# A change to a kernel

A Trainium2 kernel in raw Bass. Each change is traced through the code before it is run; then its result is given, and at the end why.

## The inputs

The reference program's inputs, by name, type and shape:

~~~text
x: float32 [4, 1024, 256]
ctx_1024: float32 [4, 77, 256]
L0_xattn_Wq: float32 [256, 256]
L0_xattn_Wk: float32 [256, 256]
L0_xattn_Wv: float32 [256, 256]
L0_xattn_Wp: float32 [256, 256]
L0_ffn_router_w: float32 [8, 256]
L0_ffn_w1: float32 [8, 256, 1024]
L0_ffn_w2: float32 [8, 1024, 256]
L1_xattn_Wv: float32 [16, 16]
L1_xattn_Wk: float32 [16, 16]
L1_xattn_Wq: float32 [16, 16]
L1_xattn_Wo: float32 [256, 256]
L1_xattn_bo: float32 [256]
L1_ffn_U1: float32 [256, 64]
L1_ffn_V1: float32 [64, 1024]
L1_ffn_b1: float32 [1024]
L1_ffn_U2: float32 [1024, 64]
L1_ffn_V2: float32 [64, 256]
L1_ffn_b2: float32 [256]
~~~

## The kernel

This version passes the check below. Parts that the changes do not touch are left out, as marked.

~~~python
import numpy as np
import concourse.bass as bass
from concourse import mybir
from contextlib import ExitStack
F32 = mybir.dt.float32
F16 = mybir.dt.float16
BF16 = mybir.dt.bfloat16
I32 = mybir.dt.int32
ACT = mybir.ActivationFunctionType
ALU = mybir.AluOpType
AX = mybir.AxisListType
ds = bass.ds
P = 128
B, S, D = 4, 1024, 256
KEYS = 77
HEADS = 16
HD = D // HEADS
NT = B * S // P
TB = S // P
DC = D // P
# ... lines 21 to 24 left out
E, HID = 8, 1024
SLOTS = 256
FULL = 2 * B * S // SLOTS
ET = FULL + E - 1
HALFT = 2 * FULL + E - 1
WSCALE = 64.0
# ... lines 31 to 35 left out
CC = {}
# ... lines 37 to 80 left out
def flat(i, n):
    return slice(i * n, (i + 1) * n)
def after(eng, sem, value):
    if isinstance(value, int) and value <= 0:
        return
    eng.wait_ge(sem, value)
def apart(eng, sem, value, passed):
    eng.wait_ge(sem, value)
    if not isinstance(value, int):
        eng.sem_inc(passed, 1)
class Place:
# ... lines 92 to 97 left out
    def sem(self, name):
        return self.ctx.enter_context(self.nc.semaphore(name))
class Lent:
    def __init__(self, G, at):
        self.G, self.at = G, at
# ... lines 103 to 114 left out
def prepare(nc, A, G):
    with ExitStack() as ctx:
        L, Q = Place(nc, ctx), Lent(G, 0)
# ... lines 118 to 136 left out
        bank = ctx.enter_context(nc.psum_tensor("prep_ps", [P, 8, 512], F32))
        s_in, s_const, s_w, s_lw = L.sem("p_in"), L.sem("p_const"), L.sem("p_w"), L.sem("p_lw")
        s_pe, s_act, s_dve, s_v = L.sem("p_pe"), L.sem("p_act"), L.sem("p_dve"), L.sem("p_v")
        s_k, s_kc, s_wo, s_copies, s_rows, s_mean = (
            L.sem(f"p_{n}") for n in ("k", "kc", "wo", "copies", "rows", "mean"))
        ident = G["const"][:, CC["ident"][0]:CC["ident"][1]]
        blocks = G["const"][:, CC["blocks"][0]:CC["blocks"][1]]
        rows = G["const"][:, CC["rows"][0]:CC["rows"][1]]
# ... lines 145 to 165 left out
        with nc.Block() as block:
# ... lines 167 to 304 left out
            def _(dve):
# ... lines 306 to 309 left out
                nc.vector.tensor_copy(w1r[:, 3, :, :], ident[0:HD, 0:HD][:, None, :].broadcast_to([HD, 8, HD])).then_inc(s_k, 1)
# ... lines 311 to 360 left out
def expert_chunk(A, ch):
# ... lines 362 to 365 left out
    return A["L0_ffn_w2"].rearrange("e r d -> (e r) d")[at:at + HID // 2, :].rearrange("(m p) d -> p m d", p=P)
def natural(x, n, a):
    rows = x.rearrange("b (g t j a r) d -> b g r j a t d", g=2, t=32, j=2, a=4, r=2)
    return rows[n // TB, n // 4 % 2, n % 4 // 2, n % 2, a, :, :]
def staged(w, ch):
    return w if ch % 4 < DC else w.rearrange("p (m d) -> p m d", d=D)
def high_of(G, ch):
    return G["experts"][:, ch * 2 * HID:ch * 2 * HID + HID]
def low_of(G, ch):
    return G["experts"][:, ch * 2 * HID + HID:(ch + 1) * 2 * HID]
# ... lines 376 to 381 left out
def attend_first(nc, A, G):
# ... lines 383 to 385 left out
    with ExitStack() as ctx:
        L = Place(nc, ctx)
        Q = G["lent"]
        x, w, xT, qhi, qhT, bd, prob = (G[n] for n in ("x", "w", "xT", "qhi", "qhT", "bd", "prob"))
# ... lines 390 to 407 left out
        w2_in = [L.sem(f"w2_in{i}_0") for i in range(2)]
# ... lines 409 to 415 left out
        xr_in, stored = ([L.sem(f"{n}{i}_0") for i in range(2)] for n in ("xr_in", "stored"))
        ch, var_ok, rstd_ok, rows_done, xT_ok, q_done, qhi_ok, hi2_ok, qlo_ok, lx_ok, lx_out, lx_in = (
            L.sem(f"{n}_0") for n in ("ch", "var_ok", "rstd_ok", "rows_done", "xT_ok", "q_done", "qhi_ok", "hi2_ok",
                                      "qlo_ok", "lx_ok", "lx_out", "lx_in"))
        qh_done, qhT_ok, bd_ok, s_done, max_ok, qT_done, qT_ok, sT_done, exp_ok = (
            L.sem(f"{n}_0") for n in ("qh_done", "qhT_ok", "bd_ok", "s_done", "max_ok", "qT_done", "qT_ok",
                                      "sT_done", "exp_ok"))
        v_ok, v_done, oe_ok, o_done, rec_ok, o_ok, oT_done, oT_ok, pr_done, x1_ok = (
            L.sem(f"{n}_0") for n in ("v_ok", "v_done", "oe_ok", "o_done", "rec_ok", "o_ok", "oT_done", "oT_ok", "pr_done",
                                      "x1_ok"))
        ch1, var1_ok, rstd1_ok, xn_ok, lo_ok, ve_ok, ve1_ok, whi_ok, wlo_ok = (
            L.sem(f"{n}_0") for n in ("ch1", "var1_ok", "rstd1_ok", "xn_ok", "lo_ok", "ve_ok", "ve1_ok", "whi_ok", "wlo_ok"))
        ident = G["const"][:, CC["ident"][0]:CC["ident"][1]]
# ... lines 429 to 432 left out
        with nc.Block() as block:
            @block.sync
            def _(sp):
                def rows(g):
                    after(sp, rows_done, 4 * (g - 1))
                    after(sp, var_ok, 4 * (g - 1))
                    load_rows(sp, A, G, g)
                def residual(g, r):
                    after(sp, x1_ok, 4 * (g - 1) + 2 * r + 2)
                    rows = A["x"].rearrange("b (g t j a r) d -> b g r a t j d", g=2, t=32, j=2, a=4, r=2)
                    for a in range(4):
                        sp.dma_start(xr[flat(a, 32), flat(r, 2), :], rows[g // 2, g % 2, r, a, :, :, :]).then_inc(xr_in[r], 16)
# ... lines 445 to 452 left out
                def logits_out(g):
                    rows = A["lx"].rearrange("(b v q a t) e -> b a q t v e", b=B, v=4, q=4, a=2)
                    sp.wait_ge(lx_ok, 4 * g + 4)
                    for q in range(4):
                        sp.dma_start(rows[g // 2, g % 2, q, :, :, :], lx[flat(q, 32), flat(g, 4), :]).then_inc(lx_out, 16)
                def logits_back(g):
                    rows = A["lx"].rearrange("(b g t j a r) e -> b g a t j (r e)", b=B, g=2, t=32, j=2, a=4)
                    sp.wait_ge(lx_out, 64 * (2 * (g // 2) + 2))
                    for a in range(4):
                        sp.dma_start(G["lx"][flat(a, 32), flat(g, 4), :].rearrange("p (j r) e -> p j (r e)", j=2),
                                     rows[g // 2, g % 2, a, :, :, :]).then_inc(lx_in, 16)
                def store(i):
                    for ok, name, rows in ((x1_ok, "x1", x1), (xn_ok, "xh", xn)):
                        sp.wait_ge(ok, 2 * i + 2)
                        sp.dma_start(A[name][flat(i, 2 * P), :].rearrange("(n p) d -> p n d", p=P),
                                     rows[:, flat(i % 2, 2), :]).then_inc(stored[i % 2], 16)
                loads = {max(k - 2, -5): [] for k in CONVERT}
                for k, c in CONVERT.items():
                    if c >= 2:
                        loads[max(k - 2, -5)].append(c)
                for k in STEPS:
                    for c in loads.get(k, []):
                        weights(c)
                    if k % 4 == 1 and tile(k + 7):
                        rows((k + 7) // 4)
# ... lines 478 to 500 left out
            def _(pool):
                def diagonal(f, i):
                    b, heads = f // 8, ds((4 * (f % 4) + 2 * i) * KEYS, 2 * KEYS)
# ... lines 504 to 542 left out
            def _(pe):
                mm = nc.tensor.matmul
                def heads_out(n, k):
# ... lines 546 to 551 left out
                    for hq in range(4):
                        last = nc.tensor.transpose(v_bank(n)[:, flat(hq, P)], oTu[:, (4 * g + hq) % 8, flat(n % 4, P)], ident)
                    last.then_inc(o_done, 1)
                def scores_by_key(k, qh):
# ... lines 556 to 560 left out
                    for q2 in range(2):
                        q = 2 * qh + q2
                        for r in range(2):
                            last = mm(sT_ps[0:KEYS, r, flat(q2, 256)],
                                      G["kcat"][0][flat(r, HR), g // 2, ds((4 * hq + q) * KEYS, KEYS)],
# ... lines 566 to 594 left out
                def heads_transposed(n, k):
# ... lines 596 to 601 left out
                    for c in range(DC):
                        last = nc.tensor.transpose(t_bank(n)[:, flat(c, P)], o[:, n % 2, flat(c, P)], ident)
# ... lines 604 to 632 left out
                def rows_transposed(f, k):
# ... lines 634 to 637 left out
                    for c in range(DC):
                        last = nc.tensor.transpose(t_ps[:, flat(c, P)], x[:, f % 8, flat(c, P)], ident)
                    last.then_inc(rows_done, 1)
                def queries(f, k):
# ... lines 642 to 644 left out
                    for c in range(DC):
                        last = mm(q_ps[:, 0:D + E], xT[:, f % 2, flat(c, P)], G["wq0"][:, c, :], start=c == 0, stop=c == DC - 1)
# ... lines 647 to 681 left out
            def _(act):
# ... lines 683 to 686 left out
                def high(f):
# ... lines 688 to 692 left out
                    nc.scalar.activation(qhi[:, f % 2, :], q_ps[:, 0:D], ACT.Copy, scale=rstd[:, f % 4, :]).then_inc(qhi_ok, 1)
                def weights(c):
# ... lines 695 to 706 left out
                    nc.scalar.activation(high_of(G, c), staging(c), ACT.Copy, scale=WSCALE).then_inc(whi_ok, 1)
                def heads(n):
                    act.wait_ge(oT_done, n + 1)
                    after(act, pr_done, n - 1)
                    nc.scalar.activation(oT[:, n % 2, :], t_bank(n), ACT.Copy).then_inc(oT_ok, 1)
                act.wait_ge(v_ok, 1)
                for k in STEPS:
                    if tile(k + 4):
                        high(k + 4)
                    if tile(k + 3):
# ... lines 717 to 719 left out
                        nc.scalar.activation(qhT[:, f % 2, :, :], qh_ps.rearrange("p (c t) -> p c t", c=DC), ACT.Copy) \
# ... lines 721 to 723 left out
                    if tile(k + 5):
# ... lines 725 to 727 left out
                        nc.scalar.activation(xT[:, f % 2, :], t_ps[:, 0:D], ACT.Copy).then_inc(xT_ok, 1)
                    if k in CONVERT:
                        weights(CONVERT[k])
                    if tile(k - 1):
# ... lines 732 to 734 left out
                        nc.scalar.activation(oTu[:, n % 8, :], v_ps[:, :], ACT.Copy).then_inc(oe_ok, 1)
                    if tile(k - 5):
                        heads(k - 5)
                    if tile(k + 1):
# ... lines 739 to 741 left out
                        nc.scalar.activation(qT[:, f % 2, :, :], qT_ps[:, :].rearrange("p (j t) -> p j t", j=8), ACT.Copy) \
# ... lines 743 to 751 left out
            def _(dve):
                nc.vector.memset(qcat[:, :, :, :], 0.0)
                nc.vector.memset(v_ps[:, :], 0.0).then_inc(v_ok, 1)
                def low(f):
                    hi = qhi[:, f % 2, :].rearrange("p (h e) -> p h e", e=HD)
                    dve.wait_ge(qhi_ok, f + 1)
                    after(dve, qT_done, f - 3)
                    nc.vector.scalar_tensor_tensor(qcat[:, f % 4, :, HD:2 * HD],
                                                   q_ps[:, 0:D].rearrange("p (h e) -> p h e", e=HD), rstd[:, f % 4, :],
                                                   hi, ALU.mult, ALU.subtract).then_inc(qlo_ok, 1)
                    nc.vector.tensor_copy(lx[:, f, :], q_ps[:, D:D + E]).then_inc(lx_ok, 1)
                def statistics(row, i, st, m, sem, at, done):
                    nc.vector.bn_stats(st[:, i, :], row).then_inc(sem, 1)
                    dve.wait_ge(sem, at + 1)
# ... lines 766 to 789 left out
                def weights(c, part=slice(0, HID)):
                    dve.wait_ge(whi_ok, c + 1)
                    nc.vector.scalar_tensor_tensor(low_of(G, c)[:, part], staging(c)[:, part], WSCALE, high_of(G, c)[:, part],
                                                   ALU.mult, ALU.subtract).then_inc(wlo_ok, 2 * (part.stop - part.start) // HID)
                def normed_result(n):
                    dve.wait_ge(rstd1_ok, n + 1)
                    nc.vector.tensor_scalar(xn[:, n % 4, :], x1[:, n % 4, :], mv1[:, n % 4, 0:1], rstd1[:, n:n + 1],
                                            ALU.subtract, ALU.mult).then_inc(xn_ok, 1)
                for k in STEPS:
# ... lines 799 to 813 left out
                    if k in CONVERT:
                        weights(CONVERT[k], flat(0, HID // 2))
# ... lines 816 to 819 left out
                    if k in CONVERT:
                        weights(CONVERT[k], flat(1, HID // 2))
# ... lines 822 to 835 left out
def allocate(nc, ctx):
    L = Place(nc, ctx)
    keys = L.sb("keys", [P, 2, B, HK], F16)
    return {
        "keys": keys, "khi": [keys[:, 0, :, :]] * 2, "kcat": [keys[:, 1, :, :]], "klo1": keys[:, 1, :, :],
        "dve_passed": L.sem("dve_passed"), "pool_passed": L.sem("pool_passed"),
# ... lines 842 to 848 left out
        "tile_expert": L.sb("tile_expert", [1, ET], I32),
        "mrows16": L.sb("mrows16", [P, 4, KEYS], F16),
    }
def allocate_first(nc, ctx, G):
    L = Place(nc, ctx)
# ... lines 854 to 857 left out
    Q = G["lent"] = Lent(G, LENT_CHUNKS * 2 * HID)
    G["prob"] = Q.sb("prob_0", [KEYS, 2, 2, 2, 512])
    G["x"], G["xT"] = L.sb("x_0", [P, 8, D]), Q.sb("xT_0", [P, 2, D])
    G["qhi"], G["qhT"] = Q.sb("qhi_0", [P, 2, D], F16), Q.sb("qhT_0", [P, 2, DC, P], F16)
    G["bd"], G["w"] = Q.sb("bd_0", [P, 2, 4, 4, KEYS], F16), Q.sb("w_0", [P, 2, HID])
    G["x_in"], G["w_in"] = [L.sem(f"x_in{i}_0") for i in range(2)], [L.sem(f"w_in{i}_0") for i in range(2)]
def route(nc, A, G):
    Q = NT // 8
    with ExitStack() as ctx:
        L = Place(nc, ctx)
# ... lines 868 to 874 left out
        nb, ends, base, single, rest, last, split, jump = (
            L.sb(f"{n}_r", [P, E]) for n in ("nb", "ends", "base", "single", "rest", "last", "split", "jump"))
# ... lines 877 to 883 left out
        cmp_, cnt, found = L.sb("cmp_r", [1, ET, E]), L.sb("cnt_r", [1, ET]), L.sb("found_r", [1, ET])
# ... lines 885 to 891 left out
        w = L.sb("w_r", [P, WB, HID])
        w_in = [L.sem(f"w_in{i}_r") for i in range(WB)]
        whi_ok, wlo_ok = L.sem("whi_ok_r"), L.sem("wlo_ok_r")
        CHUNKS = 4 * E - FIRST_CHUNKS
        rank_ps, tot_ps, tab_ps = L.bank("rank_ps"), L.bank("tot_ps"), L.bank("tab_ps")
        ch, s_shift, s_exp, s_both, s_cnt, s_hot, s_ids, s_tile, s_tab = (
            L.sem(f"{n}_r") for n in ("ch", "shift", "exp", "both", "cnt", "hot", "ids", "tile", "tab"))
        col = lambda n: G["const"][:, CC[n][0]:CC[n][1]]
        with nc.Block() as block:
# ... lines 901 to 907 left out
            def _(act):
                def weights(c):
                    act.wait_ge(w_in[c % WB], 16 * (c // WB + 1))
                    nc.scalar.activation(high_of(G, FIRST_CHUNKS + c), w[:, c % WB, :], ACT.Copy, scale=WSCALE).then_inc(whi_ok, 1)
                act.wait_ge(s_shift, 1)
                nc.scalar.activation(ex[:, :, :], pr2[:, :, :], ACT.Exp).then_inc(s_exp, 1)
                nc.scalar.activation(tokenid[:, :], col("tokenid"), ACT.Copy).then_inc(s_ids, 1)
                nc.scalar.activation(rowid[:, :, :], col("rowid")[:, :, None].broadcast_to([P, P, 2 * Q]), ACT.Copy) \
                    .then_inc(s_ids, 1)
                nc.scalar.activation(halfid[:, :, :], col("halfid")[:, :, None].broadcast_to([P, HALFT, 2 * Q]), ACT.Copy) \
# ... lines 918 to 935 left out
            def _(dve):
# ... lines 937 to 941 left out
                def weights(c):
                    dve.wait_ge(whi_ok, c + 1)
                    nc.vector.scalar_tensor_tensor(low_of(G, FIRST_CHUNKS + c), w[:, c % WB, :], WSCALE,
                                                   high_of(G, FIRST_CHUNKS + c), ALU.mult, ALU.subtract).then_inc(wlo_ok, 1)
# ... lines 946 to 955 left out
                v.tensor_tensor(pr2[:, :, :], lg[:, :, :], wide(mx), ALU.subtract).then_inc(s_shift, 1)
# ... lines 957 to 994 left out
                link(v.tensor_scalar(front[:, :], ends[:, E - 1:E], float(FULL), None, ALU.max))
                link(v.scalar_tensor_tensor(rest[:, :], last[:, :], ends[:, E - 1:E], single[:, :], ALU.add, ALU.subtract))
                link(v.tensor_scalar(last[:, :], rest[:, :], front[:, :], None, ALU.add))
                link(v.scalar_tensor_tensor(last[:, :], rest[:, :], 2.0, last[:, :], ALU.mult, ALU.min))
                link(v.tensor_tensor(base[:, :], ends[:, :], nb[:, :], ALU.subtract))
                link(v.tensor_scalar(base[:, :], base[:, :], float(SLOTS), None, ALU.mult))
                link(v.tensor_scalar(split[:, :], nb[:, :], float(SLOTS), None, ALU.mult))
                link(v.scalar_tensor_tensor(jump[:, :], last[:, :], float(P), split[:, :], ALU.mult, ALU.subtract))
                link(v.tensor_tensor(jump[:, :], jump[:, :], base[:, :], ALU.subtract))
                link(v.tensor_tensor(pos[:, :, :], inc[:, :, :], tot[:, :, :], ALU.subtract))
# ... lines 1005 to 1029 left out
                    if q + 2 < CHUNKS:
                        weights(q + 2)
                unit1 = col("unit1")[0:1, :, None].broadcast_to([1, ET, E])
                link(v.tensor_scalar(ends[:, :], ends[:, :], 2.0, None, ALU.mult))
                link(v.scalar_tensor_tensor(last[:, :], last[:, :], 1.0, single[:, :], ALU.add, ALU.mult))
                link(v.tensor_tensor(cmp_[:, :, :], unit1, ends[0:1, None, :].broadcast_to([1, ET, E]), ALU.is_gt))
                link(v.tensor_reduce(cnt[:, :], cmp_[:, :, :], AX.X, ALU.add))
                link(v.tensor_tensor(cmp_[:, :, :], unit1, last[0:1, None, :].broadcast_to([1, ET, E]), ALU.is_equal))
                link(v.tensor_tensor(cmp_[:, :, :], cmp_[:, :, :], col("rank8")[0:1, None, :].broadcast_to([1, ET, E]), ALU.mult))
                link(v.tensor_reduce(found[:, :], cmp_[:, :, :], AX.X, ALU.add))
                link(v.tensor_tensor(cnt[:, :], cnt[:, :], found[:, :], ALU.subtract))
                link(v.tensor_scalar(cnt[:, :], cnt[:, :], float(E - 1), None, ALU.min))
                v.tensor_copy(G["tile_expert"][:, :], cnt[:, :])
                dve.wait_ge(s_tab, NT // Q)
                link(v.tensor_scalar(tab[:, :], tab_ps[:, 0:HALFT], float(HALF_S), None, ALU.add))
                v.tensor_copy(G["token"][:, :], tab[:, :])
def experts(nc, A, G):
    with ExitStack() as ctx:
        L = Place(nc, ctx)
        idx = L.sb("idx_e", [P, 2], I32)
        x = L.sb("x_e", [P, 2, D])
        xT = [L.sb(f"xT_e{i}", [P, DC, SLOTS], F16) for i in range(2)]
        h = L.sb("h_e", [P, 2, 2 * SLOTS])
        hh = [L.sb(f"hh_e{i}", [P, 2, 2 * SLOTS], F16) for i in range(2)]
        y = L.sb("y_e", [P, 2, D])
        xT_ps = L.bank("xT_ps_e")
        up_ps = [L.bank(f"up_ps{i}") for i in range(4)]
        y_ps = [L.bank(f"y_ps{i}") for i in range(2)]
        idx_ok, x_in, xT_done, xhi_ok, xlo_ok, up_done = (
            L.sem(f"{n}_e") for n in ("idx_ok", "x_in", "xT_done", "xhi_ok", "xlo_ok", "up_done"))
        gelu_ok, hhi_ok, hlo_ok, down_done, y_done, y_ok, y_out = (
            L.sem(f"{n}_e") for n in ("gelu_ok", "hhi_ok", "hlo_ok", "down_done", "y_done", "y_ok", "y_out"))
# ... lines 1062 to 1073 stand in the diff
        with nc.Block() as block:
            @block.gpsimd
            def _(pool):
                def step(k, more):
                    after(pool, xT_done, k)
                    nc.gpsimd.tensor_copy(idx[:, 0:width(k) // P], G["token"][:, ds(unit(k), width(k) // P)]).then_inc(idx_ok, 1)
                    apart(pool, idx_ok, k + 1, G["pool_passed"])
                    for n in range(width(k) // P):
                        pool.indirect_dma_start(out=x[:, n, :], out_offset=None, in_=A["xh"],
                                                in_offset=bass.IndirectOffsetOnAxis(ap=idx[:, n:n + 1], axis=0)) \
                            .then_inc(x_in, 16)
                def keys(n):
                    W = 8 * KEYS
                    nc.gpsimd.tensor_tensor(
                        G["keys"][:, :, :, :].rearrange("p a b n -> p (a b n)")[:, ds(n * W, W)].rearrange("p (j k) -> p j k", j=8),
                        G["kc"][:, :, :, :, :].rearrange("p a b c k -> p (a b c k)")[:, None, ds(n * KEYS, KEYS)]
                        .broadcast_to([P, 8, KEYS]), G["blocks16"][:, :, None].broadcast_to([P, 8, KEYS]), ALU.mult).then_inc(k1_ok, 1)
                KN = 2 * B * DC
                step(0, True)
                with pool.Fori(1, 1 + KN) as k:
                    step(k, True)
                    keys(k - 1)
                with pool.Fori(1 + KN, FULL) as k:
                    step(k, True)
                for k in range(FULL, ET):
                    step(k, k + 1 < ET)
                pool.wait_ge(k1_ok, KN)
            @block.sync
            def _(sp):
                def step(k, more):
                    sp.wait_ge(y_ok, unit(k) + width(k) // P)
# ... lines 1105 to 1110 stand in the diff
                mm = nc.tensor.matmul
                def transpose(k):
                    pe.wait_ge(x_in, 16 * (unit(k) + width(k) // P))
                    after(pe, xlo_ok, k)
                    for c in range(DC):
                        for n in range(width(k) // P):
                            last = nc.tensor.transpose(xT_ps[:, ds(c * SLOTS + n * P, P)], x[:, n, flat(c, P)], ident)
                    last.then_inc(xT_done, 1)
                def awake(count):
                    for i in range(count):
                        mm(up_ps[QS - 1][:, 0:SLOTS], G["ident16"][:, :], G["experts"][:, 0:SLOTS], start=True, stop=True)
                def place(k):
                    expert = pe.value_load(G["tile_expert"][0:1, ds(k, 1)], min_val=0, max_val=E - 1)
                    return pe.snap(expert * (8 * HID))
                def step(k):
                    more = k + 1 < ET
                    at, W_ = places[k], width(k)
                    W = G["experts"]
                    def up(q):
                        after(pe, gelu_ok, k * QS + q - 3)
                        for m in (2 * q, 2 * q + 1):
                            out = up_ps[q][:, flat(m % 2, W_)]
                            for c in range(DC):
                                w = [W[:, ds(at + (c * 2 * HID + half * HID + m * P), P)] for half in range(2)]
                                mm(out, w[0], xT[0][:, c, 0:W_], start=c == 0, stop=False)
                                mm(out, w[0], xT[1][:, c, 0:W_], start=False, stop=False)
                                last = mm(out, w[1], xT[0][:, c, 0:W_], start=False, stop=c == DC - 1)
                        last.then_inc(up_done, 1)
                    def down(q):
                        pe.wait_ge(hlo_ok, k * QS + q + 1)
                        if q == 0:
                            after(pe, y_ok, unit(k))
                        for m in (2 * q, 2 * q + 1):
                            w = [W[:, ds(at + ((2 + m // 4) * 2 * HID + half * HID + m % 4 * D), D)] for half in range(2)]
                            for n in range(W_ // P):
                                a = [hh[half][:, q % 2, ds(m % 2 * W_ + n * P, P)] for half in range(2)]
                                out = y_ps[n][:, 0:D]
                                mm(out, a[0], w[0], start=m == 0, stop=False)
                                mm(out, a[0], w[1], start=False, stop=False)
                                last = mm(out, a[1], w[0], start=False, stop=m == 7)
                        last.then_inc(down_done, 1)
                    pe.wait_ge(xlo_ok, k + 1)
                    up(0)
                    up(1)
                    if more:
                        places.append(place(k + 1))
                    up(2)
                    up(3)
                    down(0)
                    down(1)
                    if more:
# ... lines 1162 to 1178 stand in the diff
                    for q in range(QS):
                        act.wait_ge(up_done, k * QS + q + 1)
                        after(act, hlo_ok, k * QS + q - 1)
                        nc.scalar.activation(h[:, q % 2, 0:2 * width(k)], up_ps[q][:, 0:2 * width(k)], ACT.Gelu,
                                             scale=1 / WSCALE).then_inc(gelu_ok, 1)
                    if more:
                        rows(k + 1)
                    act.wait_ge(down_done, k * QS + QS)
# ... lines 1187 to 1194 stand in the diff
                    dve.wait_ge(xhi_ok, k + 1)
                    nc.vector.tensor_tensor(xT[1][:, :, 0:width(k)], xT_ps[:, :].rearrange("p (c t) -> p c t", c=DC)[:, :, 0:width(k)],
                                            xT[0][:, :, 0:width(k)], ALU.subtract).then_inc(xlo_ok, 1)
                def step(k, more):
                    for q in range(QS):
                        dve.wait_ge(gelu_ok, k * QS + q + 1)
                        after(dve, down_done, k * QS + q - 1)
                        own = (slice(None), q % 2, slice(0, 2 * width(k)))
                        nc.vector.tensor_copy(hh[0][own], h[own]).then_inc(hhi_ok, 1)
                        dve.wait_ge(hhi_ok, k * QS + q + 1)
                        nc.vector.tensor_tensor(hh[1][own], h[own], hh[0][own], ALU.subtract).then_inc(hlo_ok, 1)
                    if more:
# ... lines 1207 to 1212 stand in the diff
        L = Place(nc, ctx)
        X = G["X"]
        x = L.sb("x_a", [P, 4, D])
        y1, y2 = L.sb("y1_a", [P, 4, D]), L.sb("y2_a", [P, 4, D])
        xa = L.sb("xa_a", [P, 2, D])
        stats, mv = L.sb("stats_a", [P, 4, 6]), L.sb("mv_a", [P, 4, 2])
        ve, rstd, shift = (L.sb(f"{n}_a", [P, 4, 1]) for n in ("ve", "rstd", "shift"))
        xh = L.sb("xh_a", [P, 2, D])
        xhi, xlo = L.sb("xhi_a", [P, 3, DC, 4 * P], F16), L.sb("xlo_a", [P, 3, DC, 4 * P], F16)
        nmax = L.sb("nmax_a", [P, 2, 4, DC, 8])
        mcat = L.sb("mcat_a", [P, 4, P], F16)
        mT = L.sb("mT_a", [P, 2, 4 * P], F16)
        prob = L.sb("prob_a", [KEYS, 2, 4, 4 * P])
        oTu = L.sb("oTu_a", [P, 8, 4 * P])
        rec = L.sb("rec_a", [P, 2, HEADS])
        o = L.sb("o_a", [P, 2, D])
        oT = L.sb("oT_a", [P, 2, D])
        bo = L.sb("bo_a", [P, D])
        early = L.sb("early_a", [P, 1])
        t_bank, pr_bank, v_ps, s_ps = (L.bank(f"{n}_ps_a") for n in ("t", "pr", "v", "s"))
        mT_ps = v_ps[:, 0:D].bitcast(F16)
        t_ps, pr_ps = t_bank[:, 0:D], pr_bank[:, 0:D]
        sT_ps = ctx.enter_context(nc.psum_tensor("sT_ps_a", [P, 4, 512], F32))
        x_in = [L.sem(f"x_in{i}_a") for i in range(4)]
        y_in = [L.sem(f"y_in{i}_a") for i in range(4)]
        bo_in, xb_ok, xa_ok, x2_ok, ch, var_ok, rstd_ok, shift_ok, xh_ok = (
            L.sem(f"{n}_a") for n in ("bo_in", "xb_ok", "xa_ok", "x2_ok", "ch", "var_ok", "rstd_ok", "shift_ok", "xh_ok"))
        t_done, hi_ok, lo_ok, s_done, max_ok, mc_ok, mT_done, mT_ok = (
            L.sem(f"{n}_a") for n in ("t_done", "hi_ok", "lo_ok", "s_done", "max_ok", "mc_ok", "mT_done", "mT_ok"))
        v_ok, sT_done, exp_ok, v_done, oe_ok, o_done, rec_ok, o_ok, oT_done, oT_ok, pr_done, x3_ok = (
            L.sem(f"{n}_a") for n in ("v_ok", "sT_done", "exp_ok", "v_done", "oe_ok", "o_done", "rec_ok", "o_ok", "oT_done",
                                      "oT_ok", "pr_done", "x3_ok"))
        ident = G["const"][:, CC["ident"][0]:CC["ident"][1]]
# ... lines 1246 to 1251 left out
        unit = G["f"]
# ... lines 1253 to 1255 left out
        with nc.Block() as block:
# ... lines 1257 to 1296 left out
            def _(pe):
                mm = nc.tensor.matmul
                def unit_transposed(pair):
                    pe.wait_ge(unit.xh_ok, 2 * pair + 2)
                    pe.wait_ge(o_ok, NT - 3 + pair)
                    for c in range(DC):
                        for i in range(2):
                            last = nc.tensor.transpose(sT_ps[:, pair, flat(2 * c + i, P)], unit.xh[:, 2 * pair + i, flat(c, P)], ident)
                    last.then_inc(unit.t_done, 1)
                def heads_out(n, k):
# ... lines 1307 to 1311 left out
                    for j in range(4):
                        last = nc.tensor.transpose(heads_bank(n)[:, flat(j, P)], oTu[:, (4 * g + j) % 8, flat(n % 4, P)], ident)
                    last.then_inc(o_done, 1)
                def scores(f, i):
# ... lines 1316 to 1319 left out
                    mm(sT_ps[:, i, 0:CH] if f in EARLY else s_ps[:, 0:CH], xhi[:, f // 4 % 3, i // 2, flat(f % 4, P)],
                       G["khi"][1][:, b, ds(4 * i * KEYS, CH)], start=True, stop=True).then_inc(s_done, 1)
# ... lines 1322 to 1327 left out
                def scores_by_key(k):
# ... lines 1329 to 1335 left out
                    for term in range(4):
                        for r in range(4):
                            rows, head = slice(32 * r, 32 * r + 32), 8 * c + 2 * r + i
                            keys = ds(head * KEYS, KEYS)
                            w, v = ((G["khi"][1][rows, b, keys], xhi[rows, slot, c, :]),
                                    (G["khi"][1][rows, b, keys], xlo[rows, slot, c, :]),
                                    (G["klo1"][rows, b, keys], xhi[rows, slot, c, :]),
                                    (mrows[rows, 2 * c + i, :], mT[rows, g % 2, :]))[term]
# ... lines 1344 to 1357 left out
                def heads_transposed(n):
# ... lines 1359 to 1363 left out
                    for c in range(DC):
                        last = nc.tensor.transpose(turned_bank(n)[:, flat(c, P)], o[:, n % 2, flat(c, P)], ident)
# ... lines 1366 to 1372 left out
                def rows_transposed(f):
# ... lines 1374 to 1376 left out
                    for c in range(DC):
                        last = nc.tensor.transpose(t_ps[:, flat(c, P)], xh[:, f % 2, flat(c, P)], ident)
# ... lines 1379 to 1417 left out
            def _(act):
                def high(f):
                    act.wait_ge(t_done, f + 1)
                    after(act, sT_done, 8 * (f // 4 - 2))
                    nc.scalar.activation(xhi[:, f // 4 % 3, :, flat(f % 4, P)],
                                         t_ps.rearrange("p (c t) -> p c t", c=DC), ACT.Copy).then_inc(hi_ok, 1)
                def normed_rows(f):
                    act.wait_ge(shift_ok, f + 1)
                    after(act, t_done, f - 1)
                    nc.scalar.activation(xh[:, f % 2, :], X[:, f, :], ACT.Identity, bias=shift[:, f % 4, :],
                                         scale=rstd[:, f % 4, :]).then_inc(xh_ok, 1)
                def exps(k, half):
                    act.wait_ge(sT_done, 2 * k + half + 1)
                    after(act, v_done, k - 1)
                    nc.scalar.activation(prob[:, k % 2, 2 * half:2 * half + 2, :], sT_ps[0:KEYS, 2 * half:2 * half + 2, :],
                                         ACT.Exp, scale=1.0 / 16).then_inc(exp_ok, 1)
                def values_out(k):
                    act.wait_ge(v_done, k + 1)
                    after(act, o_done, 4 * (k // 4 - 1))
                    nc.scalar.activation(oTu[:, k % 8, :], v_ps[:, :], ACT.Copy).then_inc(oe_ok, 1)
                def heads(n):
                    act.wait_ge(oT_done, n + 1)
                    after(act, pr_done, n - 1)
                    nc.scalar.activation(oT[:, n % 2, :], turned_bank(n), ACT.Copy).then_inc(oT_ok, 1)
                def unit_rows_out(pair):
                    act.wait_ge(unit.t_done, pair + 1)
                    nc.scalar.activation(unit.xhT[:, 0, :, flat(pair, 2 * P)], sT_ps[:, pair, :].rearrange("p (c t) -> p c t", c=DC),
                                         ACT.Copy).then_inc(unit.xhT_ok, 1)
                def maxima(g):
                    act.wait_ge(mT_done, g + 1)
                    after(act, sT_done, 8 * (g - 1))
                    nc.scalar.activation(mT[:, g % 2, :], mT_ps, ACT.Copy).then_inc(mT_ok, 1)
# ... lines 1450 to 1472 left out
            def _(dve):
                nc.vector.memset(mcat[:, :, :], 0.0)
                nc.vector.memset(v_ps[:, :], 0.0).then_inc(v_ok, 1)
                def rows(f):
                    s, b, i = f % TB, f // TB, f % 4
                    dve.wait_ge(y_in[i], 32 * (f // 4 + 1))
                    dve.wait_ge(x_in[i], 16 * (f // 4 + 1))
                    nc.vector.scalar_tensor_tensor(xa[:, f % 2, :], y1[:, i, :], G["cw_t"][:, s, 0, b:b + 1], x[:, i, :],
                                                   ALU.mult, ALU.add).then_inc(xa_ok, 1)
                    dve.wait_ge(xa_ok, f + 1)
                    nc.vector.scalar_tensor_tensor(X[:, f, :], y2[:, i, :], G["cw_t"][:, s, 1, b:b + 1], xa[:, f % 2, :],
                                                   ALU.mult, ALU.add).then_inc(x2_ok, 1)
                    dve.wait_ge(x2_ok, f + 1)
                    nc.vector.bn_stats(stats[:, i, :], X[:, f, :]).then_inc(ch, 1)
                    dve.wait_ge(ch, 2 * f + 1)
                    nc.vector.bn_aggr(mv[:, i, :], stats[:, i, :]).then_inc(ch, 1)
                    dve.wait_ge(ch, 2 * f + 2)
                    nc.vector.tensor_scalar(ve[:, i, :], mv[:, i, 1:2], EPS, None, ALU.add).then_inc(var_ok, 1)
                def low(f):
                    dve.wait_ge(hi_ok, f + 1)
                    place = (slice(None), f // 4 % 3, slice(None), flat(f % 4, P))
                    nc.vector.tensor_tensor(xlo[place], t_ps.rearrange("p (c t) -> p c t", c=DC), xhi[place],
                                            ALU.subtract).then_inc(lo_ok, 1)
# ... lines 1496 to 1523 left out
                def expand():
                    dve.wait_ge(G["ff_in"], 16 * FF_LOADS)
                    nc.vector.tensor_scalar(G["w1h"][:, 0, :], G["w1"][:, :], WSCALE, None, ALU.mult).then_inc(unit.w1h_ok, 1)
                    dve.wait_ge(unit.w1h_ok, 1)
                    nc.vector.scalar_tensor_tensor(G["w1h"][:, 1, :], G["w1"][:, :], WSCALE, G["w1h"][:, 0, :],
                                                   ALU.mult, ALU.subtract).then_inc(unit.w1h_ok, 1)
                for k in STEPS:
# ... lines 1531 to 1541 left out
                    if tile(f + 2):
                        rows(f + 2)
# ... lines 1544 to 1578 left out
def unit_normed(nc, dve, G, n):
# ... lines 1580 to 1582 left out
    nc.vector.tensor_scalar(f.xh[:, n % 4, :], G["X"][:, n, :], f.mv[:, n % 4, 0:1], f.rstd[:, n % 4, :],
                            ALU.subtract, ALU.mult).then_inc(f.xh_ok, 1)
# ... lines 1585 to 1594 left out
def allocate_last(nc, ctx, G):
    L = Place(nc, ctx)
    G["nc"] = nc
    G["X"] = L.sb("X", [P, NT, D])
    G["u1"], G["u2"] = L.sb("u1_f", [P, DC, RANK]), L.sb("u2_f", [P, HID // P, RANK])
    G["w1"], G["w1h"] = L.sb("v1_f", [2 * RANK, HID]), L.sb("v1h_f", [2 * RANK, 2, HID], F16)
    G["b1"], G["w2"], G["b2"] = L.sb("b1_f", [P, HID // P]), L.sb("v2_f", [2 * RANK, D]), L.sb("b2_f", [P, D])
    G["ff_in"] = L.sem("ff_in")
# ... lines 1603 to 1606 left out
    G["f"].ch, G["f"].var_ok, G["f"].rstd_ok, G["f"].xh_ok, G["f"].t_done, G["f"].xhT_ok, G["f"].w1h_ok = (
        L.sem(f"{n}_f") for n in ("ch", "var_ok", "rstd_ok", "xh_ok", "t_done", "xhT_ok", "w1h_ok"))
def feed_forward(nc, A, G):
    UNITS, U, MS = NT // 4, 4 * P, HID // P
    with ExitStack() as ctx:
        L = Place(nc, ctx)
# ... lines 1613 to 1624 left out
        b2_ok = L.sem("b2_ok_f")
        low_done, lhi_ok, llo_ok, h_done, h_ok, back_done, low2_ok, out_done, out_ok = (
            L.sem(f"{n}_f") for n in ("low_done", "lhi_ok", "llo_ok", "h_done", "h_ok", "back_done", "low2_ok", "out_done", "out_ok"))
        stored = [L.sem(f"stored{i}_f") for i in range(4)]
        ident = G["const"][:, CC["ident"][0]:CC["ident"][1]]
        u1, w1, w1h, b1, u2, w2, b2 = (G[n] for n in ("u1", "w1", "w1h", "b1", "u2", "w2", "b2"))
        with nc.Block() as block:
# ... lines 1632 to 1651 left out
            def _(pe):
                mm = nc.tensor.matmul
                def rows_transposed(pair):
# ... lines 1655 to 1657 left out
                    for c in range(DC):
                        for i in range(2):
                            last = nc.tensor.transpose(x_ps[:, flat(2 * c + i, P)], xh[:, (2 * pair + i) % 4, flat(c, P)], ident)
# ... lines 1661 to 1668 left out
                def first(u, m):
# ... lines 1670 to 1675 left out
                    for n, (half, rank) in enumerate(((0, lhi), (1, lhi), (0, llo))):
                        for i in range(2):
                            last = mm(h_ps[j % 2][:, i, :], w1h[flat(i, RANK), half, flat(m, P)], rank[flat(i, RANK), u % 2, :],
# ... lines 1679 to 1715 left out
            def _(act):
                def rows(pair):
                    act.wait_ge(t_done, pair + 1)
                    after(act, low_done, pair // 2 - 1)
                    nc.scalar.activation(xhT[:, pair // 2 % 2, :, flat(pair % 2, 2 * P)],
                                         x_ps[:, :].rearrange("p (c t) -> p c t", c=DC), ACT.Copy).then_inc(xhT_ok, 1)
                def high(u):
                    act.wait_ge(low_done, u + 1)
                    after(act, h_done, MS * (u - 1))
                    nc.scalar.activation(lhi[:, u % 2, :], low_ps, ACT.Copy).then_inc(lhi_ok, 1)
                def gelu(u, m):
# ... lines 1727 to 1729 left out
                    nc.scalar.activation(h[:, j % 4, :].rearrange("p (i t) -> p i t", i=2), h_ps[j % 2], ACT.Gelu_apprx_tanh,
                                         bias=b1[:, m:m + 1], scale=1 / WSCALE).then_inc(h_ok, 1)
                high(0)
                for u in range(UNITS):
                    more = u + 1 < UNITS
                    for m in range(MS):
                        gelu(u, m)
                        if more and m in (3, 6):
                            rows(2 * u + 2 + m // 6)
# ... lines 1739 to 1741 left out
            def _(dve):
                def rows(n):
                    unit_rows(nc, dve, G, n)
                def normed_rows(n):
                    unit_normed(nc, dve, G, n)
                def low(u):
                    dve.wait_ge(lhi_ok, u + 1)
                    after(dve, h_done, MS * (u - 1))
                    nc.vector.tensor_tensor(llo[:, u % 2, :], low_ps, lhi[:, u % 2, :], ALU.subtract).then_inc(llo_ok, 1)
# ... lines 1751 to 1762 left out
                rows(4)
                low(0)
                for u in range(UNITS):
                    if u + 1 < UNITS:
                        for n in range(4 * u + 4, 4 * u + 8):
                            if n + 1 < NT:
                                rows(n + 1)
# ... lines 1770 to 1777 left out
def program(nc, A):
    for name, shape in (("values0", [B, KEYS * D]), ("x1", [B * S, D]), ("lx", [B * S, E]), ("xh", [B * S, D]),
                        ("y", [HALFT * P, D])):
        A[name] = nc.dram_tensor(name + "_scratch", shape, F32).ap()
    with ExitStack() as ctx:
        G = allocate(nc, ctx)
        with ExitStack() as middle:
            G["experts"] = Place(nc, middle).sb("experts", [P, E * 8 * HID], F16)
# ... lines 1786 to 1790 left out
            experts(nc, A, G)
# ... lines 1792 to 1811 left out
~~~

## The check

Each version is built for the chip and then run in the instruction-level simulator with its race detector on. The run must end, and the outputs must be finite and agree with the reference within bounds. A version can fail by a data race, a semaphore race, a deadlock, NaN or inf, wrong values, a read of memory that it has not written, or a refusal by the build. The simulator fills memory that was never written with NaN and refuses most reads of bytes that still belong to an earlier tile.

## Change 1, to the kernel above

~~~diff
--- before.py
+++ after.py
@@ -1062,12 +1062,14 @@
         ident = G["const"][:, CC["ident"][0]:CC["ident"][1]]
         QS = 4
         k1_ok = L.sem("k1_ok")
+        SHORT = range(FULL, ET)
+        s_up, s_gelu, s_turned, s_hi, s_lo, s_down = (
+            L.sem(f"s_{n}_e") for n in ("up", "gelu", "turned", "hi", "lo", "down"))
         def tiles(eng, step):
             step(0, True)
             with eng.Fori(1, FULL - 1) as k:
                 step(k, True)
-            for k in range(FULL - 1, ET):
-                step(k, k + 1 < ET)
+            step(FULL - 1, True)
         short = lambda k: isinstance(k, int) and k >= FULL
         width = lambda k: P if short(k) else SLOTS
         unit = lambda k: FULL + k if short(k) else 2 * k
@@ -1105,6 +1107,9 @@
                     sp.dma_start(A["y"][ds(unit(k) * P, width(k)), :].rearrange("(n p) d -> p n d", p=P),
                                  y[:, 0:width(k) // P, :]).then_inc(y_out, 16)
                 tiles(sp, step)
+                for k in SHORT:
+                    sp.wait_ge(y_ok, unit(k) + 1)
+                    sp.dma_start(A["y"][flat(unit(k), P), :], y[:, k % 2, :]).then_inc(y_out, 16)
                 sp.wait_ge(y_out, 16 * ET)
             @block.tensor
             def _(pe):
@@ -1162,17 +1167,62 @@
                         transpose(k + 1)
                     down(2)
                     down(3)
+                def short_up(k):
+                    s, W = k - FULL, G["experts"]
+                    pe.wait_ge(xlo_ok, k + 1)
+                    pe.wait_ge(gelu_ok, FULL * QS)
+                    after(pe, s_gelu, 2 * s)
+                    for j in range(2):
+                        for c in range(DC):
+                            w = [W[:, ds(places[k] + (c * 2 * HID + half * HID + j * 512), 512)] for half in range(2)]
+                            mm(up_ps[j][:, :], xT[0][:, c, 0:P], w[0], start=c == 0, stop=False)
+                            mm(up_ps[j][:, :], xT[0][:, c, 0:P], w[1], start=False, stop=False)
+                            last = mm(up_ps[j][:, :], xT[1][:, c, 0:P], w[0], start=False, stop=c == DC - 1)
+                        last.then_inc(s_up, 1)
+                def short_turned(k):
+                    s = k - FULL
+                    after(pe, s_lo, 2 * s)
+                    for j in range(2):
+                        pe.wait_ge(s_gelu, 2 * s + j + 1)
+                        for m in range(4):
+                            last = nc.tensor.transpose(up_ps[2 + j][:, flat(m, P)], h[:, j, flat(m, P)], ident)
+                        last.then_inc(s_turned, 1)
+                def short_down(k):
+                    s, W = k - FULL, G["experts"]
+                    pe.wait_ge(y_ok, max(unit(k - 1), unit(FULL)))
+                    for m in range(8):
+                        pe.wait_ge(s_lo, 2 * s + m // 4 + 1)
+                        w = [W[:, ds(places[k] + ((2 + m // 4) * 2 * HID + half * HID + m % 4 * D), D)] for half in range(2)]
+                        a = [hh[half][:, m // 4, flat(m % 4, P)] for half in range(2)]
+                        out = y_ps[k % 2][:, 0:D]
+                        mm(out, a[0], w[0], start=m == 0, stop=False)
+                        mm(out, a[0], w[1], start=False, stop=False)
+                        last = mm(out, a[1], w[0], start=False, stop=m == 7)
+                    last.then_inc(s_down, 1)
                 places = [place(0)]
                 awake(24)
                 transpose(0)
                 awake(8)
-                for k in range(ET):
+                for k in range(FULL):
                     step(k)
+                for k in SHORT:
+                    short_up(k)
+                    if k + 1 < ET:
+                        places.append(place(k + 1))
+                        transpose(k + 1)
+                    if k > FULL:
+                        short_down(k - 1)
+                    short_turned(k)
+                short_down(ET - 1)
             @block.scalar
             def _(act):
                 def rows(k):
                     act.wait_ge(xT_done, k + 1)
-                    after(act, up_done, k * QS)
+                    if short(k):
+                        act.wait_ge(up_done, FULL * QS)
+                        after(act, s_up, 2 * (k - FULL))
+                    else:
+                        after(act, up_done, k * QS)
                     nc.scalar.activation(xT[0][:, :, 0:width(k)], xT_ps[:, :].rearrange("p (c t) -> p c t", c=DC)[:, :, 0:width(k)],
                                          ACT.Copy).then_inc(xhi_ok, 1)
                 def step(k, more):
@@ -1187,8 +1237,31 @@
                     after(act, y_out, k * 16)
                     for n in range(width(k) // P):
                         nc.scalar.activation(y[:, n, :], y_ps[n][:, 0:D], ACT.Copy, scale=1 / WSCALE).then_inc(y_ok, 1)
+                def short_result(k):
+                    act.wait_ge(s_down, k - FULL + 1)
+                    act.wait_ge(y_out, 16 * max(k - 1, FULL))
+                    nc.scalar.activation(y[:, k % 2, :], y_ps[k % 2][:, 0:D], ACT.Copy, scale=1 / WSCALE).then_inc(y_ok, 1)
+                def short_step(k):
+                    s = k - FULL
+                    for j in range(2):
+                        act.wait_ge(s_up, 2 * s + j + 1)
+                        act.wait_ge(hlo_ok, FULL * QS)
+                        after(act, s_turned, 2 * (s - 1) + j + 1)
+                        nc.scalar.activation(h[:, j, :], up_ps[j][:, :], ACT.Gelu, scale=1 / WSCALE).then_inc(s_gelu, 1)
+                    if k + 1 < ET:
+                        rows(k + 1)
+                    if s:
+                        short_result(k - 1)
+                    for j in range(2):
+                        act.wait_ge(s_turned, 2 * s + j + 1)
+                        act.wait_ge(down_done, FULL * QS)
+                        after(act, s_down, s)
+                        nc.scalar.activation(hh[0][:, j, :], up_ps[2 + j][:, :], ACT.Copy).then_inc(s_hi, 1)
                 rows(0)
                 tiles(act, step)
+                for k in SHORT:
+                    short_step(k)
+                short_result(ET - 1)
             @block.vector
             def _(dve):
                 def rows(k):
@@ -1207,6 +1280,13 @@
                         rows(k + 1)
                 rows(0)
                 tiles(dve, step)
+                for k in SHORT:
+                    s = k - FULL
+                    if k + 1 < ET:
+                        rows(k + 1)
+                    for j in range(2):
+                        dve.wait_ge(s_hi, 2 * s + j + 1)
+                        nc.vector.tensor_tensor(hh[1][:, j, :], up_ps[2 + j][:, :], hh[0][:, j, :], ALU.subtract).then_inc(s_lo, 1)
 def attend(nc, A, G):
     GROUPS = NT // 4
     with ExitStack() as ctx:
~~~

### Trace

1. The hunks in order.
 - Setup: adds `SHORT` and six semaphores; `tiles` now ends at tile FULL-1.
 - sp: a loop stores `y[:, k % 2, :]` for short tiles, counted on `y_out`.
 - pe: `short_up` (banks `up_ps[0..1]`, `s_up`), `short_turned` (`up_ps[2..3]`, `s_turned`), `short_down` (`y_ps[k % 2]`, `s_down`), and a new loop order.
 - act: the wait in `rows`, plus `short_result` (`y`, `y_ok`) and `short_step` (`h`, `hh[0]`, `s_gelu`, `s_hi`).
 - dve: `hh[1]`, `s_lo`.

2. Numbers. FULL = 2*4*1024/256 = 32 and ET = 39, so SHORT is 32..38. unit(31) = 62, unit(32) = 64, unit(38) = 70. After tile 31, gelu_ok = up_done = hlo_ok = down_done = 128, y_ok = 64 and xhi_ok = xlo_ok = 33, since `step(31, True)` calls `rows(32)`.

3. Layout of `short_up`. Stationary `xT[0][:, c, 0:P]` is [128 d, 128 tokens]; moving `w[0]` is 512 columns at c*2048 + half*1024 + j*512, the same chunk that `up` reads in pieces of m*P. The output is 512 fp32, exactly one bank. Each bank has one group, started by `start=c == 0` on its first matmul only. The terms hi*hi, hi*lo and lo*hi match `up`. This is sound.

4. Does the turned data match `short_down`? `h[:, j, flat(m, P)]` is [tokens, 128 hidden] in F32, turned with the `ident` used for F32 rows, into four quarters of bank 2+j. The four transposes accumulate nothing, so sharing one bank does them no harm. `hh[half][:, m // 4, flat(m % 4, P)]` is therefore hidden block m by token, and `(2 + m // 4) * 2 * HID + half * HID + m % 4 * D` is the old address. WSCALE is divided out at the Gelu and again in `short_result`. Values agree.

5. Are the `up_ps` banks safe? `short_up(32)` waits gelu_ok 128, so all four banks are drained. At s=1, `after(pe, s_gelu, 2 * s)` waits for both earlier gelus. `short_turned` at s=1 waits s_lo 2, and s_lo follows s_hi, so both readers of banks 2 and 3 have finished. ACT and DVE read one bank of that pair in turn through `s_hi`. The Trainium skill's PSUM page says that two engines on one bank and quadrant collide, reads included; these waits keep them apart.

6. `h`, `hh` and `xT`. `h[:, j]` is overwritten after hlo_ok 128 and s_turned 2*(s-1)+j+1: for s=0 the latter is skipped, for s=1 it is 1 then 2, for s=6 it is 11 then 12. Correct. `hh[0]` waits down_done 128 and s_down s; `hh[1]` inherits this through s_hi. `rows(33)` on ACT waits up_done 128 and s_up 2, so `short_up(32)` has read `xT[0]`. The DVE write of `xT[1]` follows through xhi_ok. `rows(32)` gets s_up 0, skipped, with up_done 128 in its place. These close.

7. Deadlock? At k=32 PE runs up, transpose(33) with xlo_ok 33 already present, then turned; ACT runs both gelus, `rows(33)` on xT_done 34, then waits s_turned. DVE runs `rows(33)`, then s_hi. At k=33 PE needs xlo_ok 34, then short_down(32) on s_lo 1 and 2, then short_turned(33). ACT's `short_result(32)` needs s_down 1, which PE reaches before turned(33), and turned(33) needs only s_lo 2, which short_down(32) has already waited for, and gelus already issued. At the end, `short_down(38)` needs s_lo 14 and `short_result(38)` needs s_down 7. No cycle.

8. `y_ps`. `short_down(32)` and (33) wait y_ok 64, so tile 31 has left both banks. `short_down(34)` waits unit(33) = 65, so result 32 has left bank 0. `short_down(38)` waits 69, so results 32..36 are out. Sound.

9. The output buffer `y`. Before, every tile waited `after(act, y_out, k * 16)`: all earlier stores were complete before ACT wrote `y`, so one store at a time was in flight. Now ACT has `act.wait_ge(y_out, 16 * max(k - 1, FULL))`. For k=32 and k=33 the value is 512, exactly all full stores. For k=34 it is 528, meant to say that store 32 has released slot 0.

10. Can another store feed that 528? SP issues store 33 after `sp.wait_ge(y_ok, unit(k) + 1)` = 66. y_ok 66 comes from `short_result(33)`, which waited only y_out 512. Nothing on SP waits for store 32. ACT issues `short_result(33)` before `short_result(34)`, so store 33 may be running when ACT waits for 528. Both stores add to the one semaphore `y_out`.

11. Does one SP queue close it? The Trainium skill's DMA page says that completion is not FIFO per issuing engine, that each store's 16 is made of increments by engines finishing separately, and that two DMAs in flight on one semaphore can let the wait pass before the first has landed. With 10 increments from store 32 and 6 from store 33 the value is 528 while store 32 still reads `y[:, 0, :]`, which `short_result(34)` then overwrites. Nothing closes it. It recurs for k=35 (544, stores 33 and 34) through k=38 (592, stores 36 and 37).

12. The final `sp.wait_ge(y_out, 16 * ET)` = 624 counts every store, so it is sound. On the Pool side, `x_in` still gathers one tile at a time behind xT_done, unchanged.

13. Weighing. Values, banks, slots of `h` and `hh`, and the wait cycle all hold. What remains is the wait on `y_out` at 528 and above, which increments of two unordered stores can meet. That is a semaphore race by structure, present whatever the timing; the overwrite of `y` behind it is only its possible consequence. The forecast is a report of a semaphore race on `y_out`.

Verdict before the run: it fails with a semaphore race (chance of passing: 8 in 100).

### Result

The version failed with a semaphore race.

~~~text
SemaphoreRace: Activation (I-21050) waits for semaphore $193 y_out_e >= 528, which can be met by SP (I-6249) (incremented it to 528) and also by SP (I-6251) (incremented it to 544): on hardware the wait may pass after either.
~~~

## Trying a fix

Steps 10 and 11 found this: Activation's 528 is `short_result(34)`'s wait; SP I-6249 is store 32, reaching 528, and I-6251 is store 33, reaching 544. SP must order each short store after its predecessor's full count; both slots of `y` stay in use.

~~~diff
--- before.py
+++ after.py
@@ -1109,4 +1109,5 @@
                 tiles(sp, step)
                 for k in SHORT:
+                    sp.wait_ge(y_out, 16 * k)
                     sp.wait_ge(y_ok, unit(k) + 1)
                     sp.dma_start(A["y"][flat(unit(k), P), :], y[:, k % 2, :]).then_inc(y_out, 16)
~~~

Store 33 now starts only after `y_out` 528, so its increments follow those that ACT's wait counts; likewise up to 592. At k=32 SP waits for 512, supplied by the 32 full stores. The new risk is a deadlock, but each wait needs only stores already issued, while ACT can fill the other slot. No semaphore or memory is added. A hidden fault elsewhere remains possible, though the printed bank, slot and count waits close. Chance of passing: 91 in 100.

The patched version stopped with an error in the simulator.

~~~text
RuntimeError: Attempt to update semaphore #119 stored0_f but uncleared and last updated by p_mean
~~~

### A second try, on top of the first

The first fault is gone: no race on `y_out_e` is reported, and one that it hid shows. Semaphore #119, last updated as `p_mean`, is updated uncleared as `stored0_f`. `p_mean` is allocated last in `prepare`, so its `ExitStack` frees it first; `stored0_f` therefore likely is the first name after the fresh numbers ran out. The change's line `s_up, s_gelu, s_turned, s_hi, s_lo, s_down = (` took six more, before `feed_forward` allocates `stored`. A repair must give all six back, which also covers `stored1_f` to `stored3_f`. The full tiles leave 128 on `up_done`, `gelu_ok`, `hlo_ok` and `down_done`; short tiles can count on from there, with turns interleaved on `up_done`. `y_done`, declared but never used, can carry `s_hi`. Clearing instead would rest on lines left out.

~~~diff
--- before.py
+++ after.py
@@ -1064,6 +1064,5 @@
         k1_ok = L.sem("k1_ok")
         SHORT = range(FULL, ET)
-        s_up, s_gelu, s_turned, s_hi, s_lo, s_down = (
-            L.sem(f"s_{n}_e") for n in ("up", "gelu", "turned", "hi", "lo", "down"))
+        DONE, s_hi = FULL * QS, y_done
         def tiles(eng, step):
             step(0, True)
@@ -1172,6 +1171,5 @@
                     s, W = k - FULL, G["experts"]
                     pe.wait_ge(xlo_ok, k + 1)
-                    pe.wait_ge(gelu_ok, FULL * QS)
-                    after(pe, s_gelu, 2 * s)
+                    pe.wait_ge(gelu_ok, DONE + 2 * s)
                     for j in range(2):
                         for c in range(DC):
@@ -1180,18 +1178,18 @@
                             mm(up_ps[j][:, :], xT[0][:, c, 0:P], w[1], start=False, stop=False)
                             last = mm(up_ps[j][:, :], xT[1][:, c, 0:P], w[0], start=False, stop=c == DC - 1)
-                        last.then_inc(s_up, 1)
+                        last.then_inc(up_done, 1)
                 def short_turned(k):
                     s = k - FULL
-                    after(pe, s_lo, 2 * s)
+                    pe.wait_ge(hlo_ok, DONE + 2 * s)
                     for j in range(2):
-                        pe.wait_ge(s_gelu, 2 * s + j + 1)
+                        pe.wait_ge(gelu_ok, DONE + 2 * s + j + 1)
                         for m in range(4):
                             last = nc.tensor.transpose(up_ps[2 + j][:, flat(m, P)], h[:, j, flat(m, P)], ident)
-                        last.then_inc(s_turned, 1)
+                        last.then_inc(up_done, 1)
                 def short_down(k):
                     s, W = k - FULL, G["experts"]
                     pe.wait_ge(y_ok, max(unit(k - 1), unit(FULL)))
                     for m in range(8):
-                        pe.wait_ge(s_lo, 2 * s + m // 4 + 1)
+                        pe.wait_ge(hlo_ok, DONE + 2 * s + m // 4 + 1)
                         w = [W[:, ds(places[k] + ((2 + m // 4) * 2 * HID + half * HID + m % 4 * D), D)] for half in range(2)]
                         a = [hh[half][:, m // 4, flat(m % 4, P)] for half in range(2)]
@@ -1200,5 +1198,5 @@
                         mm(out, a[0], w[1], start=False, stop=False)
                         last = mm(out, a[1], w[0], start=False, stop=m == 7)
-                    last.then_inc(s_down, 1)
+                    last.then_inc(down_done, 1)
                 places = [place(0)]
                 awake(24)
@@ -1221,6 +1219,5 @@
                     act.wait_ge(xT_done, k + 1)
                     if short(k):
-                        act.wait_ge(up_done, FULL * QS)
-                        after(act, s_up, 2 * (k - FULL))
+                        act.wait_ge(up_done, max(DONE, k * QS - 2))
                     else:
                         after(act, up_done, k * QS)
@@ -1240,5 +1237,5 @@
                         nc.scalar.activation(y[:, n, :], y_ps[n][:, 0:D], ACT.Copy, scale=1 / WSCALE).then_inc(y_ok, 1)
                 def short_result(k):
-                    act.wait_ge(s_down, k - FULL + 1)
+                    act.wait_ge(down_done, DONE + k - FULL + 1)
                     act.wait_ge(y_out, 16 * max(k - 1, FULL))
                     nc.scalar.activation(y[:, k % 2, :], y_ps[k % 2][:, 0:D], ACT.Copy, scale=1 / WSCALE).then_inc(y_ok, 1)
@@ -1246,8 +1243,7 @@
                     s = k - FULL
                     for j in range(2):
-                        act.wait_ge(s_up, 2 * s + j + 1)
+                        act.wait_ge(up_done, k * QS + j + 1)
                         act.wait_ge(hlo_ok, FULL * QS)
-                        after(act, s_turned, 2 * (s - 1) + j + 1)
-                        nc.scalar.activation(h[:, j, :], up_ps[j][:, :], ACT.Gelu, scale=1 / WSCALE).then_inc(s_gelu, 1)
+                        nc.scalar.activation(h[:, j, :], up_ps[j][:, :], ACT.Gelu, scale=1 / WSCALE).then_inc(gelu_ok, 1)
                     if k + 1 < ET:
                         rows(k + 1)
@@ -1255,7 +1251,6 @@
                         short_result(k - 1)
                     for j in range(2):
-                        act.wait_ge(s_turned, 2 * s + j + 1)
-                        act.wait_ge(down_done, FULL * QS)
-                        after(act, s_down, s)
+                        act.wait_ge(up_done, k * QS + 2 + j + 1)
+                        act.wait_ge(down_done, DONE + s)
                         nc.scalar.activation(hh[0][:, j, :], up_ps[2 + j][:, :], ACT.Copy).then_inc(s_hi, 1)
                 rows(0)
@@ -1288,5 +1283,5 @@
                     for j in range(2):
                         dve.wait_ge(s_hi, 2 * s + j + 1)
-                        nc.vector.tensor_tensor(hh[1][:, j, :], up_ps[2 + j][:, :], hh[0][:, j, :], ALU.subtract).then_inc(s_lo, 1)
+                        nc.vector.tensor_tensor(hh[1][:, j, :], up_ps[2 + j][:, :], hh[0][:, j, :], ALU.subtract).then_inc(hlo_ok, 1)
 def attend(nc, A, G):
     GROUPS = NT // 4
~~~

The version now allocates no more semaphores than the passing kernel, so `stored0_f` should again get a fresh number. Each short tile adds four to `up_done`, so `k * QS` is its base: 129 and 130 for tile 32's ups, 131 and 132 for its turns. Each continued semaphore keeps one incrementing engine. The dropped turn wait is implied by the larger `up_done` count. The risk is an offset slip, or a later fault not yet reached by the run. Chance of passing: 88 in 100.

The patched version passed the check.

The pass confirms the semaphore count as second fault; the patched version was not run on a chip. SP's wait cures the race but over-orders: store 33 can no longer overlap store 32. "SP must order" is too strong: one semaphore per half would do for the race, though it takes one more number. "A repair must give all six back" is unproven. That `p_mean` is "allocated last" guesses at left-out lines.

## Why change 1 failed

The rule is that a wait may count two stores on one semaphore only if the later store's increments are ordered after the wait, or after the increments that it counts, or if the wait counts both stores in full. It follows from the DMA behaviour in step 11. Before the change `after(act, y_out, k * 16)` kept it: ACT wrote `y` for tile k only after all k earlier stores.

The second rule concerns the number of semaphores: a name given a number that an ended phase has used must not update it uncleared. The change's six new names shifted the later allocations, and with none added the build and the run go through. That the fresh numbers had run out is likely, since part of the allocation is left out.

On a chip, the Trainium skill's DMA page says two DMAs sharing a semaphore can satisfy a wait before the first has landed; ACT could then overwrite `y[:, 0, :]` under store 32. Not run.

The trace in hindsight. The forecast was right about the first fault. Steps 9 to 11 decided it: the wait for 528, store 33 released by `y_ok` 66 alone, and two stores counted on one semaphore. The trace did not count semaphores, and step 1 lists the six new ones without asking whether numbers remained for later phases; that second fault showed only once the race was gone. So step 13 is false where it says that what remains is the wait on `y_out`: the semaphore numbers remained as well. The patched version keeps the layout, the banks and the slots that steps 3 to 8 closed, and it passes the simulator. Steps 5 to 7 name semaphores that it folds into `up_done`, `gelu_ok`, `hlo_ok`, `down_done` and `y_done`, so the six separate counters never passed a run. The overwrite behind the race was not run.

To carry over. When a change lets two DMA stores be in flight where one was before, check whether a wait for the earlier store counts on a semaphore that the later store also raises; then give each buffer half its own, or order the later store after that wait or after the increments that it counts, or let the wait count both stores. Count the semaphores that a change adds, too: later phases draw on the same numbers.
